# A change to a kernel

A Trainium2 kernel in raw Bass. Each change is traced through the code before it is run; then its result is given, and at the end why.

## The inputs

The reference program's inputs, by name, type and shape:

~~~text
x: float32 [16, 256, 128]
ctx_768: float32 [16, 64, 96]
L0_attn_Wqkv: float32 [384, 128]
L0_attn_Wout: float32 [128, 128]
L0_attn_bout: float32 [128]
L0_xattn_Wq: float32 [128, 128]
L0_xattn_Wk: float32 [96, 128]
L0_xattn_Wv: float32 [96, 128]
L0_xattn_Wo: float32 [128, 128]
L0_xattn_bo: float32 [128]
L0_ffn_gate_w: float32 [64, 128]
L0_ffn_gate_b: float32 [64]
L0_ffn_w1: float32 [64, 88, 128]
L0_ffn_w2: float32 [64, 128, 88]
L0_ffn_w3: float32 [64, 88, 128]
L0_ffn_ws1: float32 [176, 128]
L0_ffn_ws2: float32 [128, 176]
L0_ffn_ws3: float32 [176, 128]
L1_attn_W_qkv: float32 [128, 3072]
L1_attn_b_qkv: float32 [3072]
L1_attn_W_out: float32 [1024, 128]
L1_attn_b_out: float32 [128]
L1_xattn_Wq: float32 [128, 1024]
L1_xattn_Wk: float32 [96, 1024]
L1_xattn_Wv: float32 [96, 1024]
L1_xattn_Wo: float32 [1024, 128]
L1_xattn_bo: float32 [128]
L1_ffn_router_prob: float32 [4, 256, 4]
L1_ffn_norm_w: float32 [128]
L1_ffn_norm_b: float32 [128]
L1_ffn_q_w: float32 [128, 128]
L1_ffn_q_b: float32 [128]
L1_ffn_k_w: float32 [128, 128]
L1_ffn_k_b: float32 [128]
L1_ffn_v_w: float32 [128, 128]
L1_ffn_v_b: float32 [128]
L1_ffn_o_w: float32 [128, 128]
L1_ffn_o_b: float32 [128]
~~~

## The kernel

This version passes the check below. Parts that the changes do not touch are left out, as marked.

~~~python
import numpy as np
import concourse.bass as bass
from concourse import mybir
from contextlib import ExitStack
FP32 = mybir.dt.float32
BF16 = mybir.dt.bfloat16
I32 = mybir.dt.int32
U32 = mybir.dt.uint32
ALU = mybir.AluOpType
ACT = mybir.ActivationFunctionType
AX = mybir.AxisListType
SEQS, T, D = 16, 256, 128
TOK = SEQS * T
CTX, DC = 64, 96
E, TOPK, CAP = 64, 6, 64
FI = 88
EPS = 1e-5
ROUNDS = CAP // 8
XW = D + E
BIG = 3.0e38
AB = (0, 1)
ITERS = SEQS // 2
class Attn:
    def __init__(self, name, heads, dh, ctx=False, causal=None, scale=None):
        self.name, self.heads, self.dh, self.ctx, self.causal = name, heads, dh, ctx, causal
        self.scale = scale
        self.big = dh == 64
        self.per = 32 // dh if not self.big else 0
        self.keys = CTX if ctx else T
# ... lines 30 to 34 left out
NESTED = [(e, D >> e) for e in range(4)]
S_STEPS = {L0: [(jp, kind) for jp in range(2) for kind in ("low", "high0", "high1")],
           L0X: [0], L1: list(range(8)), L1X: [0, 1],
           L1F: [(jp, qtile) for jp in range(2) for qtile in range(2)]}
ROUNDS_T = {L0: 4, L0X: 1, L1: 4, L1X: 2, L1F: 2}
def woven(*rows):
    spread = [((n + 0.5) / len(row), r, step) for r, row in enumerate(rows) for n, step in enumerate(row)]
    return [step for _, _, step in sorted(spread, key=lambda x: x[:2])]
def context_steps(a, s):
    return [("K", a, s, 0), ("CK", a, s, 0), ("V", a, s, 0)]
# ... lines 45 to 48 left out
        first = st("Q", 0, 1) + st("K", 0, 1) + st("C", 0)
# ... lines 50 to 58 left out
def head_steps(a, s):
    out = []
    for g in range(ROUNDS_T[a]):
        out += [("T", a, s, g, k) for k in range(2 if a is L1 else 1)]
        if g:
            out.append(("P", a, s, g - 1))
    return out + [("P", a, s, ROUNDS_T[a] - 1)]
def tail_steps(a, s, meanwhile=()):
    if a.big:
        out = [("D", a, s, 0), *meanwhile, ("B", a, s, 0), ("B", a, s, 1), ("W", a, s, 0), ("W", a, s, 1)]
    else:
        out = [("A1", a, s, 0), *meanwhile, ("A2", a, s, 0), ("W", a, s, 0)]
    return out + [("L", a, s, 0)]
def phase1_streams():
    main = lambda s: (project_steps(L0, s) + head_steps(L0, s) + tail_steps(L0, s, context_steps(L0X, s))
                      + [("XT", L0X, s, 0)] + project_steps(L0X, s) + head_steps(L0X, s) + tail_steps(L0X, s))
    router = lambda s: ([("XT", "R", s, 0)] + [(k, "R", s, 0) for k in ("R1", "RN", "R2", "R3")]
                        + ([("RL", "R", s, i) for i in range(4)] if s == 1 else []))
    return [main(s) for s in AB] + [router(s) for s in AB]
def phase3_streams():
    front = lambda s: [("Z", "F", s, 0), ("Y", "F", s, 0), ("L", "F", s, 0), ("XT", L1, s, 0)]
    main = lambda s: (project_steps(L1, s) + head_steps(L1, s)
                      + tail_steps(L1, s, context_steps(L1X, s))
                      + [("XT", L1X, s, 0)] + project_steps(L1X, s) + head_steps(L1X, s) + tail_steps(L1X, s)
                      + [("XT", L1F, s, 0)] + project_steps(L1F, s) + head_steps(L1F, s) + tail_steps(L1F, s))
    return [main(s) for s in AB] + [front(s) for s in AB]
TURNS1 = ("A B A B A C A4 B A2 B A2 C B2 A D A B C A D B A2 D B C B4 D A B C A B D B D A2 B A B A2 D B A B A "
          "B2 A B D A B A2 B4 A B2 A D A B2 A B2 A2 B2 A")
TURNS3 = ("A B5 A B A2 B A3 B A2 B2 A B A B A B A2 B2 A B A B A B A B A D B2 A B2 A B A B2 A B A B D A2 B2 D "
          "A2 B A D B A B C A B C B C B2 A2 B3 C A B5 A B A B A B2 A4 B5 A2 B2 A3 B A B A5 B2 A2 B2 A4 B4 A B "
          "A B A B A B A B5 A2 B A B2 A3 B A2 B A7 B A3")
AHEAD1, AHEAD3 = (36, 31, 0, 0), (43, 46, 4, 4)
def interleaved(streams, turns, aheads):
    at = [n % len(stream) for n, stream in zip(aheads, streams)]
    out = []
    for turn in turns.split():
        k = "ABCD".index(turn[0])
        for _ in range(int(turn[1:] or 1)):
            out.append((streams[k][at[k]], 1 if at[k] < aheads[k] else 0))
            at[k] = (at[k] + 1) % len(streams[k])
    assert sorted(map(str, out)) == sorted(str((step, 1 if i < n else 0)) for stream, n in zip(streams, aheads)
                                           for i, step in enumerate(stream))
    return out
UNIT_BANK = (0, 2, 4, 5, 6, 7)
UNITS = len(UNIT_BANK)
RINGS = {"p1": {"Q": (0, 1), "O": (2, 3), "M": (4, 5)},
         "p3": {"Q": (0, 1), "O": (2,), "D": (3,), "M": (4, 5)}}
def fills(step):
    kind, a = step[0], step[1]
    if kind == "S":
        return ["Q"]
    if kind == "T":
        return ["Q"] if a.big else ["Q", "Q"]
    if kind == "P":
        sums = ["D"] if a.big and step[3] == 0 else []
        if a is L1:
            return sums + ["O"]
        if a is L1X:
            return sums + ["O", "M"]
        return ["O"] if step[3] == 0 else []
    if kind == "B":
        return ["Q"]
    if kind in ("D", "L", "C", "CK", "RN", "RL", "Z", "Y") or kind == "W" and step[3]:
        return []
    return ["M"]
class Ledger:
    def __init__(self, tag, steps):
        self.use, self.per, self.ahead = {}, [0] * UNITS, dict(steps)
        rings = RINGS[tag]
        turn = {k: 0 for k in rings}
        for step, _ in steps:
            for i, kind in enumerate(fills(step)):
                ring = rings[kind]
                b = ring[turn[kind] % len(ring)]
                turn[kind] += 1
                self.use[step, i] = (b, self.per[b])
                self.per[b] += 1
    def same_unit(self, fill, other):
        return self.use[fill][0] == self.use[other][0]
def decoder_program(nc, inp, out):
    ctx = ExitStack()
    with ctx:
        def sb(name, shape, dt=FP32):
            return ctx.enter_context(nc.sbuf_tensor(name, shape, dt))
        def sem(name):
            return ctx.enter_context(nc.semaphore(name))
        def pair(name, shape, dt=FP32):
            return [sb(f"{name}{s}", shape, dt) for s in AB]
        flat = lambda t: t.rearrange("p a b -> p (a b)")
        xg = nc.dram_tensor("xg", [TOK, XW], FP32, kind="Internal").ap()
        zd = nc.dram_tensor("zd", [TOK * TOPK, D], FP32, kind="Internal").ap()
        xz = nc.dram_tensor("xz", [TOK, D], FP32, kind="Internal").ap()
        xtd = nc.dram_tensor("xtd", [SEQS * D, T], FP32, kind="Internal").ap()
        ident = sb("ident", [128, 128])
        ident_b = sb("ident_b", [128, 128], BF16)
        neg_ident = sb("neg_ident", [128, 128], BF16)
        ident_inf = sb("ident_inf", [128, 128], BF16)
        ident_add = sb("ident_add", [128, 128], BF16)
        tri_s = sb("tri_s", [128, 3, 128], BF16)
        tri_t = sb("tri_t", [128, 4, 128], BF16)
        full_mask = sb("full_mask", [128, 1], BF16)
        sel_h = sb("sel_h", [128, 16, 128], BF16)
        head_mask = sb("head_mask", [128, 24])
        slot_mask = sb("slot_mask", [128, 6])
        ones_g = sb("ones_g", [128, 2, 4, 32])
        ones_x = sb("ones_x", [128, 2, 4, 32])
        spread_b = sb("spread_b", [128, 8, 128], BF16)
        part_cols = sb("part_cols", [128, 2])
        upper = sb("upper", [128, 64])
        upper_b = sb("upper_b", [128, 64], BF16)
        w0_qkv = sb("w0_qkv", [128, 384])
        w0_o = sb("w0_o", [128, 128])
        b0_o = sb("b0_o", [128, 128])
        wx_q = sb("wx_q", [128, 128])
        wx_kv = sb("wx_kv", [DC, 256])
        bx_o = sb("bx_o", [128, 128])
        gate_w = sb("gate_w", [128, E])
        gate_b = sb("gate_b", [128, E])
        ws13 = sb("ws13", [128, 4, FI])
        ws2 = sb("ws2", [FI, 2, 128])
        w_late = sb("w_late", [128, 9216])
        w1_qkv = w_late[:, 0:3072]
        w1x_q = w_late[:, 3072:4096]
# ... lines 182 to 263 left out
        psum = ctx.enter_context(nc.psum_tensor("psum", [128, 8, 512], FP32))
# ... lines 265 to 269 left out
        class Sync:
            def __init__(self, tag):
                n = lambda name: [sem(f"{tag}_{name}{s}") for s in AB]
                self.full = [sem(f"{tag}_full{b}") for b in range(UNITS)]
                self.free = [sem(f"{tag}_free{b}") for b in range(UNITS)]
                self.x_in = n("x_in")
                self.ctx_in = n("ctx_in")
                self.x_ready = n("x_ready")
                self.res_ready = n("res_ready")
                self.moments_ready = n("moments_ready")
                self.eps_added = n("eps_added")
                self.stats_ready = n("stats_ready")
                self.rstd_ready = n("rstd_ready")
                self.q16 = n("q16")
                self.k_masked = n("k_masked")
                self.k16 = n("k16")
                self.rec_ready = n("rec_ready")
                self.out_done = n("out_done")
                if tag == "p1":
                    self.r_neg = n("r_neg")
                    self.r_link = n("r_link")
                    self.r_masked = n("r_masked")
                    self.r_keyed = n("r_keyed")
                    self.key_moved = n("key_moved")
                    self.xt_kept = n("xt_kept")
                    self.sorted = sem(f"{tag}_sorted")
                else:
                    self.r_split = n("r_split")
                    self.r_parts = n("r_parts")
                    self.x_normed = n("x_normed")
                    self.f_link = n("f_link")
                    self.once_added = n("once_added")
                    self.scaled = n("scaled")
                    self.f_moments_ready = n("f_moments_ready")
                    self.f_rstd_ready = n("f_rstd_ready")
                    self.f_x_ready = n("f_x_ready")
                    self.routed_in = n("routed_in")
        p1, p3 = Sync("p1"), Sync("p3")
        LNS = {("p1", L0): 0, ("p1", L0X): 1,
               ("p3", L1): 0, ("p3", L1X): 1, ("p3", L1F): 2}
        LN_PER = {"p1": 2, "p3": 3}
        ATTN = {("p1", L0): 0, ("p1", L0X): 1, ("p3", L1): 0, ("p3", L1X): 1, ("p3", L1F): 2}
        ATTN_PER = {"p1": 2, "p3": 3}
        CASTS_Q = {L0: 1, L0X: 2, L1: 1, L1X: 3, L1F: 5}
        CASTS_K = {L0: 1, L0X: 2, L1: 1, L1X: 3, L1F: 4}
        CASTS_PER = {("p1", "q"): 2, ("p3", "q"): 5, ("p1", "k"): 2, ("p3", "k"): 4}
        NARROW = {L0: 1, L0X: 2, L1F: 1}
        NARROW_PER = {"p1": 2, "p3": 1}
        plan = {"p1": interleaved(phase1_streams(), TURNS1, AHEAD1),
                "p3": interleaved(phase3_streams(), TURNS3, AHEAD3)}
        def carry_wait(eng):
            eng.sem_inc(passed, 1)
        ledger = {tag: Ledger(tag, steps) for tag, steps in plan.items()}
        sync = {"p1": p1, "p3": p3}
        class View:
            def __init__(self, tag, it, later=0):
                self.tag, self.it, self.later, self.y = tag, it, later, sync[tag]
            def at(self, per, n):
                return self.it * per + (self.later * per + n)
            def unit_at(self, step, i, extra):
                b, n = ledger[self.tag].use[step, i]
                per = ledger[self.tag].per[b]
                return self.it * per + ((self.later + 1 - ledger[self.tag].ahead[step]) * per + n + extra)
            def may_fill(self, step, i=0):
                return self.free(step, i), self.unit_at(step, i, 1)
            def filled(self, step, i=0):
                return self.full(step, i), self.unit_at(step, i, 1)
            def drained(self, step, i=0):
                return self.free(step, i), self.unit_at(step, i, 2)
            def follows(self, step, other, i=0, j=0):
                return ledger[self.tag].same_unit((step, i), (other, j))
            def bank(self, step, i=0):
                return psum[:, UNIT_BANK[ledger[self.tag].use[step, i][0]], :]
            def pair(self, step, i=0):
                b = UNIT_BANK[ledger[self.tag].use[step, i][0]]
                return psum[:, b:b + 2, :]
            def full(self, step, i=0):
                return self.y.full[ledger[self.tag].use[step, i][0]]
            def free(self, step, i=0):
                return self.y.free[ledger[self.tag].use[step, i][0]]
            def ln(self, which):
                return self.at(LN_PER[self.tag], LNS[self.tag, which] + 1)
            def attn(self, a):
                return self.at(ATTN_PER[self.tag], ATTN[self.tag, a] + 1)
            def q_cast(self, a, half=0):
                return self.at(CASTS_PER[self.tag, "q"], CASTS_Q[a] + half)
            def k_cast(self, a, half=0):
                return self.at(CASTS_PER[self.tag, "k"], CASTS_K[a] + half)
            def narrow(self, a):
                return self.at(NARROW_PER[self.tag], NARROW[a])
            def wide(self, a):
                return self.at(2, ATTN[self.tag, a] + 1)
            def once(self):
                return self.at(1, 1)
            def first(self):
                return isinstance(self.it, int) and self.it < 0
        def previous_x(a):
            return {L0X: L0, "R": L0X, L1X: L1, L1F: L1X}[a]
        def x_source(tag, a, s):
            if a is L1:
                return x_ffn[s]
            if a == "R":
                return xs[s][:, :, 0:D]
            if a is L1F:
                return x_norm[s][:, :, :]
            return x_tok[s][:, :, :]
        def tri_queries(a):
            return 128 if a is L0 else 0
        rows64 = lambda n: slice(64 * n, 64 * n + 64)
        rows32 = lambda n: slice(32 * n, 32 * n + 32)
        def tensor_step(pe, v, step):
# ... lines 381 to 511 left out
            elif kind == "N":
# ... lines 513 to 521 left out
                else:
                    for n, t in enumerate((0, 1, 1) if a is L0 else (0, 1)):
                        for r in range(0, 128, 32):
                            last = mm(bank[r:r + 32, n * 128:(n + 1) * 128], peak[s][:, t, :], neg_ident[:, :],
                                      start=True, stop=True)
                last.then_inc(v.full(step), 1)
            elif kind == "T":
                g = step[3]
                if g == 0 and (a is not L1 or step[4] == 0):
                    pe.wait_ge(*v.drained(("N", a, s, 0)))
                    if not a.big:
                        pe.wait_ge(y.k_masked[s], v.narrow(a))
                pe.wait_ge(*v.may_fill(step))
                banks = v.pair(step)
                if a is L1:
# ... lines 537 to 547 left out
                    for u in range(2):
                        for w in range(2):
# ... lines 550 to 552 left out
                            last = mm(diagonal, ident_add[r, r], tri_t[r, 2 * u, :].unsqueeze(1).to_broadcast([64, 2, 128]),
                                      start=False, stop=True, skip_group_check=True)
                    last.then_inc(v.full(step), 1)
                elif a is L1X:
                    carry_wait(pe)
# ... lines 558 to 564 left out
                    for gg in range(2):
                        cols = slice(256 * gg, 256 * gg + 256)
                        for u, x, w in where:
                            r, o, c = slice(64 * u, 64 * u + 64), slice(64 * w, 64 * w + 64), 2 * (2 * g + gg) + x
                            last = mm(banks[o, x, cols], kx[s][r, c, :], qt[s][r, c, :],
                                      start=False, stop=True, skip_group_check=True)
                    last.then_inc(v.full(step), 1)
                else:
                    pe.wait_ge(*v.may_fill(step, 1))
                    quad = [(v.pair(step, j // 2)[:, j % 2, :], slice(32 * j, 32 * j + 32)) for j in range(4)]
                    if a is L0X:
# ... lines 576 to 579 left out
                        for i in range(2):
                            for j, (bank, r) in enumerate(quad):
                                last = mm(bank[64 * i:64 * i + 64, 0:256], km[a][s][r, i, :], qt[s][r, 0, :],
                                          start=False, stop=True, skip_group_check=True)
                                if i == 1 and j % 2 == 1:
                                    last.then_inc(v.full(step, j // 2), 1)
                    else:
                        for j, (bank, r) in enumerate(quad):
# ... lines 588 to 593 left out
                        for k in range(2):
                            q0 = k * tri_queries(a)
                            for j, (bank, r) in enumerate(quad):
# ... lines 597 to 599 left out
                                if a is L1F and k == 1 and j % 2 == 1:
                                    last.then_inc(v.full(step, j // 2), 1)
                        if a is L0:
                            for w in range(4):
                                for j, (bank, _) in enumerate(quad):
# ... lines 605 to 609 left out
                                    if w == 3 and j % 2 == 1:
                                        last.then_inc(v.full(step, j // 2), 1)
            elif kind == "P":
                g = step[3]
# ... lines 614 to 622 left out
                if a is L1:
                    slot = 4 * (g % 2)
                    o_fill, d_fill = (step, 1 if g == 0 else 0), (("P", a, s, 0), 0)
                    pe.wait_ge(*v.may_fill(*o_fill))
                    bank = v.bank(*o_fill)
                    for j in range(2):
                        for k in range(2):
                            for u in range(2):
                                h = 4 * g + 2 * j + u
                                last = mm(bank[64 * u:64 * u + 64, j * 256:(j + 1) * 256],
                                          v_big[s][:, k, h * 64:(h + 1) * 64],
                                          prob[s][:, slot + 2 * k + u, j * 256:(j + 1) * 256],
                                          start=(k == 0), stop=(k == 1))
                    last.then_inc(v.full(*o_fill), 1)
                    if g == 0:
                        pe.wait_ge(*v.may_fill(*d_fill))
                    sums = v.bank(*d_fill)
                    for k in range(2):
# ... lines 641 to 648 left out
                    if g == 3:
                        last.then_inc(v.full(*d_fill), 1)
                elif a is L1X:
                    n = 1 if g == 0 else 0
                    d_fill = ("P", a, s, 0), 0
                    for x in range(2):
                        pe.wait_ge(*v.may_fill(step, n + x))
                    carry_wait(pe)
                    for gg in range(2):
                        cols = slice(256 * gg, 256 * gg + 256)
                        for r, x, w in ((0, 0, 0), (1, 0, 1), (0, 1, 1), (1, 1, 0)):
# ... lines 660 to 662 left out
                            if gg == 1 and (x, w) in ((0, 1), (1, 0)):
                                last.then_inc(v.full(step, n + x), 1)
                    if g == 0:
                        pe.wait_ge(*v.may_fill(*d_fill))
                    sums = v.bank(*d_fill)
                    for gg in range(2):
# ... lines 669 to 674 left out
                    if g == 1:
                        last.then_inc(v.full(*d_fill), 1)
                else:
                    fill = ("P", a, s, 0), 0
                    if g == 0:
                        pe.wait_ge(*v.may_fill(*fill))
                    bank = v.bank(*fill)
                    slot = 4 * (g % 2)
# ... lines 683 to 700 left out
                    if g == ROUNDS_T[a] - 1:
                        last.then_inc(v.full(*fill), 1)
            elif kind == "A1":
                bank = v.bank(step)
                pe.wait_ge(*v.drained(("P", a, s, 0)))
                pe.wait_ge(*v.may_fill(step))
                for t in range(2):
                    for c in range(2):
                        last = nc.tensor.transpose(bank[:, 128 * (2 * t + c):128 * (2 * t + c) + 128],
                                                   heads_out[s][:, 256 * c + 128 * t:256 * c + 128 * t + 128], ident[:, :])
                last.then_inc(v.full(step), 1)
            elif kind == "A2":
                bank = v.bank(step)
                if not v.follows(step, ("A1", a, s, 0)):
                    pe.wait_ge(*v.drained(("A1", a, s, 0)))
                pe.wait_ge(*v.may_fill(step))
                for t in range(2):
                    last = nc.tensor.transpose(bank[:, 128 * t:128 * t + 128], att[s][:, t, :], ident[:, :])
                last.then_inc(v.full(step), 1)
            elif kind == "B":
                i, banks = step[3], v.pair(step)
                if i == 0:
                    pe.wait_ge(y.r_parts[s], v.wide(a))
                pe.wait_ge(*v.may_fill(step))
                for j in range(4):
                    last = mm(banks[:, j // 2, (j % 2) * 256:(j % 2) * 256 + 256], spread_b[:, 4 * i + j, :],
                              rdiag[s][:, :, :], start=True, stop=True)
                last.then_inc(v.full(step), 1)
            elif kind == "W":
                whole = ("W", a, s, 0)
                bank = v.bank(whole)
                before = ("B", a, s, step[3]) if a.big else ("A2", a, s, 0)
                if a.big or not v.follows(step, before):
                    pe.wait_ge(*v.drained(before))
                if step == whole:
                    pe.wait_ge(*v.may_fill(step))
                if a is L1F:
                    for e, m in NESTED:
                        p = 64 * (e % 2)
                        last = mm(bank[p:p + 64, (e // 2) * 128:(e // 2) * 128 + 128], att_t[s][:, 64 * e:64 * e + 64],
                                  wf_o[:, e, :], start=(e < 2), stop=True, skip_group_check=True)
                elif a.big:
                    w = {L1: w1_o, L1X: w1x_o}[a]
                    for t in range(2):
                        for u in range(4 * step[3], 4 * step[3] + 4):
                            last = mm(bank[:, t * 128:(t + 1) * 128], qt[s][:, u, t * 128:(t + 1) * 128], w[:, u, :],
                                      start=(u == 0 and t == 0), stop=(u == 7), skip_group_check=True)
                    if step == whole:
                        return
                else:
                    w = w0_o[:, :] if a is L0 else wx_o
                    for t in range(2):
                        last = mm(bank[:, t * 128:(t + 1) * 128], att_t[s][:, t * 128:(t + 1) * 128], w,
                                  start=True, stop=True)
                last.then_inc(v.full(whole), 1)
            elif kind == "R1":
                if not v.follows(step, ("XT", "R", s, 0)):
                    pe.wait_ge(*v.drained(("XT", "R", s, 0)))
                pe.wait_ge(*v.may_fill(step))
                bank = v.bank(step)
                for t in range(2):
                    last = mm(bank[:, t * E:(t + 1) * E], r_xt[s][:, t * 128:(t + 1) * 128], gate_w[:, :],
                              start=True, stop=True)
                last.then_inc(v.full(step), 1)
            elif kind == "R2":
                pe.wait_ge(y.r_masked[s], v.once())
                pe.wait_ge(*v.may_fill(step))
                bank = v.bank(step)
                for t in range(2):
                    last = mm(bank[halves[s], t * 128:(t + 1) * 128], r_mask[s][:, t, :], ident_b[:, :],
                              start=True, stop=True)
                last.then_inc(v.full(step), 1)
            elif kind == "R3":
                if not v.follows(step, ("R2", "R", s, 0)):
                    pe.wait_ge(*v.drained(("R2", "R", s, 0)))
                pe.wait_ge(*v.may_fill(step))
                carry_wait(pe)
                mm(v.bank(step)[halves[s], 0:256], upper_b[halves[s], :], r_maskt[s][halves[s], :],
                   start=True, stop=True).then_inc(v.full(step), 1)
        def absent_step(pe, v, step):
            for i in range(len(fills(step))):
                pe.wait_ge(*v.may_fill(step, i))
                pe.sem_inc(v.full(step, i), 1)
                pe.sem_inc(v.free(step, i), 1)
        def scalar_step(act, v, step):
            kind, a, s = step[0], step[1], step[2]
            y, copy = v.y, nc.scalar.copy
            if kind == "XT":
                if a == "R":
                    act.wait_ge(y.xt_kept[s], v.at(16, 1))
                act.wait_ge(*v.filled(step))
                bank = v.bank(step)
                if a is L1F:
                    for e, m in NESTED:
                        c = slice(64 * e, 64 * e + 64)
                        last = nc.scalar.activation(xt_nested[s][0:m, c], bank[0:m, c], ACT.Identity,
                                                    bias=bf_cols[0:m, 1:2], scale=bf_cols[0:m, 0:1])
                else:
                    last = copy(r_xt[s] if a == "R" else xt[s][:, :], bank[:, 0:256])
                last.then_inc(v.free(step), 1)
            elif kind == "Q":
                i, bank = step[3], v.bank(step)
                act.wait_ge(*v.filled(step))
                if a is L1 or a is L1F:
                    for j in range(2):
                        c = 2 * i + j
                        bias = b1_qk[:, c:c + 1] if a is L1 else bf_cols[:, 2 + j:3 + j]
                        last = nc.scalar.activation(qt[s][:, c, :], bank[:, j * 256:(j + 1) * 256], ACT.Identity,
                                                    bias=bias)
                elif a is L0X:
                    last = copy(qt[s][:, 0, :], bank[:, 0:256])
                else:
                    last = copy(flat(qt[s][:, 2 * i:2 * i + 2, :]), bank[:, :])
                last.then_inc(v.free(step), 1)
            elif kind == "K":
                i, bank = step[3], v.bank(step)
                act.wait_ge(*v.filled(step))
                if a is L1:
                    if i == 3:
                        act.wait_ge(y.res_ready[s], v.attn(L1))
                    for j in range(2):
                        c = 2 * i + j
                        last = nc.scalar.activation(kt[s][:, c, :], bank[:, j * 256:(j + 1) * 256], ACT.Identity,
                                                    bias=b1_qk[:, 8 + c:9 + c])
                elif a is L0X:
                    last = copy(kx0[s], bank[:, 0:CTX])
                else:
                    last = copy(flat(kx[s]), bank[:, :])
                last.then_inc(v.free(step), 1)
            elif kind == "C":
                half = step[3]
# ... lines 832 to 838 left out
                if a is L0 or a is L1F:
                    act.wait_ge(y.k_masked[s], v.narrow(a))
                    copy(flat(kb[s][:, 0:a.per, :]), flat(km[a][s])).then_inc(y.k16[s], 1)
            elif kind == "V" and a not in (L1, L1F):
                bank = v.bank(step)
# ... lines 844 to 853 left out
                else:
                    last = copy(flat(vx[s][:, :, :]), bank[:, :])
                last.then_inc(v.free(step), 1)
            elif kind == "N":
                act.wait_ge(*v.filled(step))
# ... lines 859 to 866 left out
                else:
                    n = 384 if a is L0 else 256
                    last = copy(shift_n[s][:, 0:n], bank[:, 0:n])
                last.then_inc(v.free(step), 1)
            elif kind == "T":
                g = step[3]
# ... lines 873 to 878 left out
                for i in range(len(fills(step))):
                    act.wait_ge(*v.filled(step, i))
                    nc.scalar.activation(prob[s][:, slot + 2 * i:slot + 2 * i + 2, 0:n], v.pair(step, i)[:, :, 0:n], ACT.Exp,
                                         scale=a.scale).then_inc(v.free(step, i), 1)
            elif kind == "P":
                g = step[3]
                if a is L1:
                    fill = step, 1 if g == 0 else 0
                    act.wait_ge(*v.filled(*fill))
                    copy(flat(qt[s][:, 2 * g:2 * g + 2, :]), v.bank(*fill)).then_inc(v.free(*fill), 1)
                elif a is L1X:
                    units = qt[s][:, 4 * g:4 * g + 4, :].rearrange("p (g x) t -> p x g t", x=2)
# ... lines 891 to 895 left out
                elif g == ROUNDS_T[a] - 1:
                    fill = ("P", a, s, 0), 0
                    act.wait_ge(*v.filled(*fill))
                    copy(heads_out[s], v.bank(*fill)).then_inc(v.free(*fill), 1)
            elif kind == "A2":
                act.wait_ge(*v.filled(step))
                copy(att_t[s], v.bank(step)[:, 0:256]).then_inc(v.free(step), 1)
            elif kind == "R1":
                act.wait_ge(y.r_neg[s], v.once())
                for t in range(2):
                    last = nc.scalar.activation(r_exp[s][:, t, :], v.bank(step)[:, t * E:(t + 1) * E], ACT.Exp,
                                                bias=r_col[s][:, t:t + 1], accum_out=r_col[s][:, 2 + t:3 + t])
                last.then_inc(v.free(step), 1)
            elif kind == "R2":
                act.wait_ge(*v.filled(step))
                copy(r_maskt[s][halves[s], :], v.bank(step)[halves[s], 0:256]).then_inc(v.free(step), 1)
        def layer_norm_sums(dve, v, s, which, src):
            y = v.y
            for t in range(2):
                last = nc.vector.bn_stats(stats[s][:, t, :], src[:, t, :])
            last.then_inc(y.stats_ready[s], 1)
            dve.wait_ge(y.stats_ready[s], v.ln(which))
            carry_wait(dve)
            for t in range(2):
                last = nc.vector.bn_aggr(moments[s][:, t, :], stats[s][:, t, :])
            last.then_inc(y.moments_ready[s], 1)
# ... lines 922 to 935 left out
        def vector_step(dve, v, step):
# ... lines 937 to 959 left out
            elif kind == "V" and a in (L1, L1F):
# ... lines 961 to 966 left out
                else:
                    for t in range(2):
                        last = tt(va_f[s][:, t, :, 0:16], bank[:, t * 128:(t + 1) * 128].rearrange("p (h d) -> p h d", h=8),
                                  bf_v[:, :].rearrange("p (h d) -> p h d", h=8), ALU.add)
                last.then_inc(v.free(step), 1)
            elif kind == "S":
                which, banks, pk = S_STEPS[a][step[3]], v.pair(step), peak[s]
# ... lines 974 to 977 left out
                elif a is L1X:
                    mine = slice(8 * which, 8 * which + 8)
                    for u in range(2):
                        dst = pk[:, :, mine].rearrange("p t (c u) -> p u t c", u=2)[:, u, :, :]
                        src = banks[:, u, :].rearrange("p (t c k) -> p t c k", t=2, c=4)
                        last = nc.vector.tensor_reduce(dst, src, axis=AX.X, op=ALU.max)
                    last.then_inc(v.free(step), 1)
                    return
                elif a is L0X:
                    dst, src = pk[:, :, 0:8], banks.rearrange("p t (h k) -> p t h k", h=8)
                else:
# ... lines 989 to 995 left out
                    else:
                        i0 = 0 if part == "high0" else 2
                        dst = pk[:, 1, 8 * jp:8 * jp + 8].rearrange("p (j i) -> p j i", j=2)[:, :, i0:i0 + 2]
                        src = banks.rearrange("p j (i k) -> p j i k", i=2)
                nc.vector.tensor_reduce(dst, src, axis=AX.X, op=ALU.max).then_inc(v.free(step), 1)
            elif kind == "D":
                fill = ("P", a, s, 0), 0
                dve.wait_ge(*v.filled(*fill))
                r, part = rsum[s][:, :], rpart[s][:, :]
                split = nc.vector.scalar_tensor_tensor
                nc.vector.reciprocal(r, v.bank(*fill)[:, 0:128]).then_inc(v.free(*fill), 1)
                dve.wait_ge(*v.drained(*fill))
                for i in range(2):
# ... lines 1009 to 1018 left out
            elif kind == "B":
# ... lines 1020 to 1026 left out
                unit = flat(qt[s][:, 4 * i:4 * i + 4, :])
                tt(unit, unit, flat(v.pair(step)), ALU.mult).then_inc(v.free(step), 1)
            elif kind == "A1":
                dve.wait_ge(*v.filled(step))
# ... lines 1031 to 1035 left out
                tt(dst, by_head[:, :, 0:a.dh], rec[s][:, 0:n].unsqueeze(2).to_broadcast([128, n, a.dh]),
                   ALU.mult).then_inc(v.free(step), 1)
            elif kind == "W" and (step[3] or not a.big):
                step = ("W", a, s, 0)
                dve.wait_ge(*v.filled(step))
                dve.wait_ge(y.res_ready[s], v.attn(a))
                tt(summed[s][:, :, :], v.bank(step)[:, 0:256].rearrange("p (t d) -> p t d", t=2), x_res[s][:, :, :],
                   ALU.add).then_inc(v.free(step), 1)
                dve.wait_ge(*v.drained(step))
                layer_norm_sums(dve, v, s, a, summed[s])
# ... lines 1046 to 1069 left out
                def linked(ins):
                    link[0] += 1
                    ins.then_inc(y.r_link[s], 1)
                    dve.wait_ge(y.r_link[s], v.at(7, link[0]))
                    carry_wait(dve)
# ... lines 1075 to 1091 left out
            elif kind == "R3":
# ... lines 1093 to 1097 left out
                dve.wait_ge(zeroed, 24 * 16)
                tt(new, v.bank(step)[rows, 0:256], token_key[rows, :], ALU.add).then_inc(v.free(step), 1)
                dve.wait_ge(*v.drained(step))
                tt(new, new, r_maskt[s][rows, :], ALU.mult).then_inc(y.r_keyed[s], 1)
# ... lines 1102 to 1181 left out
        def load1(sp, seq, s):
            row = lambda name: inp[name][bass.ds(seq, 1), :, :]
            sp.dma_start(x_in[s], row("x").rearrange("o (t p) d -> p (o t) d", p=128)).then_inc(p1.x_in[s], 16)
            sp.dma_start(xt_in[s], row("xT").rearrange("o d t -> d (o t)")).then_inc(p1.x_in[s], 16)
        def load_context(sp, y, seq, s):
            sp.dma_start(ctx_t[s][:, :, :], inp["ctxT2"][bass.ds(seq, 1), :, :].rearrange(
                "o d (a k) -> d (o a) k", a=2)).then_inc(y.ctx_in[s], 16)
        def load3(sp, seq, s):
            sp.dma_start(x3_in[s][:, :, :], xz[bass.ds(seq * T, T), :].rearrange(
                "(t p) w -> p t w", p=128)).then_inc(p3.x_in[s], 16)
        def load_routed(sp, seq, s):
            sp.dma_start(routed[s].rearrange("p t k d -> p t (k d)"), zd[bass.ds(seq * T * TOPK, T * TOPK), :].rearrange(
                "(t p k) d -> p t (k d)", p=128, k=TOPK)).then_inc(p3.routed_in[s], 16)
# ... lines 1195 to 1218 left out
        def run_transfers(sp, tag):
            def body(it, aheads, left=ITERS):
                for step, ahead in plan[tag]:
                    if ahead in aheads:
                        transfer_step(sp, View(tag, it, ahead), step, left > ahead + 1)
            body(-1, (1,))
            with sp.Fori(0, ITERS - 2) as it:
                body(it, (0, 1))
            body(ITERS - 2, (0, 1), 2)
            body(ITERS - 1, (0,), 1)
        NB, CHUNKS, HALVES = 8, 4, 2 * SEQS
# ... lines 1230 to 1248 left out
        def shared_tokens(k):
            return f_xt[k // 16][:, 128 * (k % 16):128 * (k % 16) + 128]
        XT_BANK, UP_BANKS, Y_BANK, F_BANKS, Z_BANK = 0, (2, 3, 4), 6, (1, 5), 7
        merged = sem("merged")
        sort_link = sem("sort_link")
        final_ready = sem("final_ready")
        slots_full = sem("slots_full")
        rows_ready = sem("rows_ready")
        w13_in = sem("w13_in")
        w3_in = sem("w3_in")
        w2_in = [sem(f"w2_in{p}") for p in AB]
        gathered = [sem(f"gathered{c}") for c in range(CHUNKS)]
        scattered = sem("scattered")
        e_xt_full = sem("e_xt_full")
        e_xt_ready = sem("e_xt_ready")
        e_h_full = sem("e_h_full")
        e_act = sem("e_act")
        e_link = sem("e_link")
        e_h_ready = sem("e_h_ready")
        e_y_full = sem("e_y_full")
        e_y_ready = sem("e_y_ready")
        scores_ready = sem("scores_ready")
        f_xt_in = [sem(f"f_xt_in{q}") for q in range(4)]
        f_h_full = sem("f_h_full")
        f_tanh = sem("f_tanh")
        f_link = sem("f_link")
        f_h_ready = sem("f_h_ready")
        f_z_full = sem("f_z_full")
        f_z_out = sem("f_z_out")
        f_stored = [sem(f"f_stored{p}") for p in AB]
        p3_ready = sem("p3_ready")
        def expert_steps():
            half = iter(range(2, HALVES))
            def shared(n):
                out = []
                for k in [k for _, k in zip(range(n), half)]:
                    out += [("F2", k - 2), ("F1", k)]
                return out
            out = [("merge", 0), ("F1", 0), ("F1", 1), ("slots", 0)] + shared(10)
            for c in range(CHUNKS):
                out += [("XT", c, 0)] + shared(1) + [("XT", c, 1)] + shared(1) + [("UP", c)] + shared(1)
                out += [("DOWN", c, 0)] + shared(1) + [("DOWN", c, 1)] + shared(1)
            return out + shared(HALVES) + [("F2", HALVES - 2), ("F2", HALVES - 1)]
        def experts_tensor(pe):
            mm = nc.tensor.matmul
            for b in range(UNITS):
                pe.wait_ge(p1.free[b], ITERS * ledger["p1"].per[b] + 1)
            for step in expert_steps():
                kind, c = step[0], step[1]
                if kind == "merge":
                    pe.wait_ge(p1.sorted, ITERS * 2 * ROUNDS + 1)
                    for u in AB:
                        last = mm(psum[0:E, Y_BANK, CAP * u:CAP * u + CAP], ident[:, E * u:E * u + E], lists,
                                  start=True, stop=True)
                    last.then_inc(merged, 1)
                elif kind == "slots":
                    pe.wait_ge(final_ready, 1)
                    for u in AB:
                        last = mm(psum[64 * u:64 * u + 64, Y_BANK, 0:32], final, ident[0:E, u:E:2], start=True, stop=True)
                    last.then_inc(slots_full, 1)
                elif kind == "F1":
                    if c % 8 == 0:
                        pe.wait_ge(f_xt_in[c // 8], 16)
                    if c >= 2:
                        pe.wait_ge(f_h_ready, c - 1)
                    for i in range(4):
                        last = mm(psum[0:FI, F_BANKS[c % 2], 128 * i:128 * i + 128], ws13[:, i, :], shared_tokens(c),
                                  start=True, stop=True)
                    last.then_inc(f_h_full, 1)
                elif kind == "F2":
                    pe.wait_ge(f_h_ready, c + 1)
                    if c % 2 == 0 and c:
                        pe.wait_ge(f_z_out, c // 2)
                    z = psum[:, Z_BANK, 128 * (c % 2):128 * (c % 2) + 128]
                    for i in AB:
                        mm(z, f_hid[c % 2][:, i, :], ws2[:, i, :], start=(i == 0), stop=False)
                    mm(z, shared_tokens(c), ident[:, :], start=False, stop=True).then_inc(f_z_full, 1)
                elif kind == "XT":
                    if step[2] == 0:
                        pe.wait_ge(gathered[c], 16 * NB)
                    if c or step[2]:
                        pe.wait_ge(e_xt_ready, 2 * c + step[2])
                    for n in range(4):
                        last = mm(psum[:, XT_BANK, n * 128:n * 128 + 128], e_x[c][:, 4 * step[2] + n, 0:D], ident[:, :],
                                  start=True, stop=True)
                    last.then_inc(e_xt_full, 1)
                elif kind == "UP":
                    pe.wait_ge(e_xt_ready, 2 * c + 2)
                    if c == 0:
                        pe.wait_ge(w13_in, 32)
                        pe.wait_ge(w3_in, 16)
                    for n in range(NB):
# ... lines 1341 to 1395 left out
            def linked(ins):
                links[0] += 1
                ins.then_inc(sort_link, 1)
                dve.wait_ge(sort_link, links[0])
# ... lines 1400 to 1451 left out
        def experts_pool(pool):
            pool.wait_ge(rows_ready, 1)
            pool.wait_ge(zeroed, 24 * 16)
            for q in AB:
                pool.wait_ge(p1.out_done[q], ITERS * 16 + 1)
            for c in range(CHUNKS):
                for n in range(NB):
# ... lines 1459 to 1472 left out
        def experts_transfers(sp):
            for q in AB:
                sp.wait_ge(p1.xt_kept[q], ITERS * 16 + 1)
            for q in range(4):
                sp.dma_start(f_xt[q // 2][:, 1024 * (q % 2):1024 * (q % 2) + 1024].rearrange("d (n t) -> d n t", n=4),
                             xtd[4 * q * D:4 * q * D + 4 * D, :].rearrange("(n d) t -> d n t", d=D)).then_inc(f_xt_in[q], 16)
            for q in AB:
                sp.wait_ge(p1.r_keyed[q], ITERS)
            sp.dma_start(e_w3[0], inp["w3T"][:, 0:32, :]).then_inc(w3_in, 16)
            for p in AB:
# ... lines 1483 to 1518 left out
        def dram(name):
            if isinstance(name, tuple):
                return inp[name[0]].rearrange("(j u e) o -> u j e o", u=2, e=16)[name[1]]
            if name in ("L1_Wout", "L1_Wo"):
                return inp[name].rearrange("(c p) o -> p c o", p=128)
            return inp[name]
        block = ctx.enter_context(nc.Block())
        @block.sync
        def _(sp):
            for s in AB:
                for sems in (p1.out_done, p1.key_moved, p1.xt_kept, p3.out_done):
                    sp.sem_inc(sems[s], 1)
            for dst, name in consts:
                sp.dma_start(dst, dram(name)).then_inc(consts_in, 16)
            for s in AB:
                load1(sp, s, s)
                load_context(sp, p1, s, s)
            sp.wait_ge(cleared, 1)
            for dst, name in loads1:
                sp.dma_start(dst, dram(name)).then_inc(weights1_in, 16)
            for dst, name in small3:
                sp.dma_start(dst, dram(name)).then_inc(weights_in, 16)
            for e, m in NESTED:
                p = 64 * (e % 2)
                o_w = inp["o_w"].rearrange("(j i d) o -> i j d o", i=2, d=16)
                sp.dma_start(wf_o[0:max(16, m // 2), e, 0:m], o_w[0, 0:max(1, m // 32), :, 0:m]).then_inc(weights_in, 16)
                if m > 16:
                    sp.dma_start(wf_o[64:64 + m // 2, e, 0:m], o_w[1, 0:m // 32, :, 0:m]).then_inc(weights_in, 16)
                sp.dma_start(bf_o[p:p + 64, e // 2, 0:m], inp["o_b"][p:p + 64, 0:m]).then_inc(weights_in, 16)
            sp.wait_ge(zero_filled, 1)
            zrows = zd.rearrange("(n p r) d -> n p (r d)", p=128, r=8)
            for n in range(24):
                sp.dma_start(zrows[n], zeros).then_inc(zeroed, 16)
            sp.dma_start(e_w1, inp["w1T"]).then_inc(w13_in, 16)
            sp.dma_start(e_w3[1], inp["w3T"][:, 32:64, :]).then_inc(w13_in, 16)
            run_transfers(sp, "p1")
            experts_transfers(sp)
            for p in AB:
                sp.wait_ge(f_stored[p], 16 * SEQS // 2)
            for s in AB:
                load3(sp, s, s)
                load_context(sp, p3, s, s)
            sp.wait_ge(scattered, 4 * 16 * NB)
            for s in AB:
                load_routed(sp, s, s)
            run_transfers(sp, "p3")
            for s in AB:
                sp.wait_ge(p3.out_done[s], ITERS * 16 + 1)
        N3 = len(small3) + len(late3) + len(wide3) + 3 * len(NESTED) - 1
        def run_phase(eng, tag, do_step):
            def body(it, aheads):
                for step, ahead in plan[tag]:
                    if ahead in aheads:
                        do_step(eng, View(tag, it, ahead), step)
                    elif do_step is tensor_step:
                        absent_step(eng, View(tag, it, ahead), step)
            body(-1, (1,))
            with eng.Fori(0, ITERS - 1) as it:
                body(it, (0, 1))
            body(ITERS - 1, (0,))
        @block.tensor
        def _(pe):
            pe.wait_ge(consts_ready, 1)
            pe.wait_ge(weights1_in, 16 * len(loads1))
            run_phase(pe, "p1", tensor_step)
            experts_tensor(pe)
            pe.wait_ge(p3_ready, 1)
            run_phase(pe, "p3", tensor_step)
        @block.scalar
        def _(act):
            for dst, src in moved:
                act.dma_start(dst, src).then_inc(consts_in, 16)
            act.wait_ge(consts_ready, 1)
            run_phase(act, "p1", scalar_step)
            experts_scalar(act)
            act.wait_ge(p3_ready, 1)
            run_phase(act, "p3", scalar_step)
        @block.vector
        def _(dve):
            for y in (p1, p3):
                for b in range(UNITS):
                    dve.sem_inc(y.free[b], 1)
            dve.sem_inc(p1.sorted, 1)
            ms, cp, ts = nc.vector.memset, nc.vector.tensor_copy, nc.vector.tensor_scalar
            ms(wf_o[:, :, :], 0.0)
            for s in AB:
                ms(shift[s][:, :, :], 0.0)
                ms(rdiag[s][:, :, :], 0.0)
                ms(xt_nested[s][:, :], 0.0)
                ms(peak[s][:, :, :], 0.0)
                ms(r_sel[s], BIG)
                ms(va0[s], 0.0)
                ms(va_x[s], 0.0)
            ms(bf_o[:, :, :], 0.0).then_inc(cleared, 1)
            ms(zeros, 0.0).then_inc(zero_filled, 1)
            dve.wait_ge(cleared, 1)
            for s in AB:
                ms(va0[s][:, :, :, 8:9], 1.0)
                ms(va0[s][:, :, :, 40:41], 1.0)
                for i in range(2):
                    ms(va_x[s][64 * i:64 * i + 64, :, 32 * i + 16:32 * i + 17], 1.0)
            ms(full_mask[:, :], -250.0)
            dve.wait_ge(consts_in, 16 * (len(consts) + len(moved)))
            ts(tri_s[:, 0, :], tri[:, 0:128], -250.0, None, ALU.mult)
            ts(tri_t[:, 0, :], tri[:, 128:256], -250.0, None, ALU.mult)
# ... lines 1624 to 1649 left out
            last.then_inc(consts_ready, 1)
            dve.wait_ge(weights1_in, 16 * len(loads1))
            run_phase(dve, "p1", vector_step)
            experts_vector(dve)
# ... lines 1654 to 1658 left out
        def _(pool):
            nc.gpsimd.memset(eps[:, 0:2], EPS)
            nc.gpsimd.memset(eps[:, 2:4], EPS * EPS)
            nc.gpsimd.memset(power[:, :], -0.5)
            nc.gpsimd.memset(scale_v[:, :], 1.0 + EPS)
            pool.wait_ge(weights1_in, 16 * len(loads1))
            run_phase(pool, "p1", pool_step)
            experts_pool(pool)
            pool.wait_ge(p3_ready, 1)
            run_phase(pool, "p3", pool_step)
# ... lines 1669 to 1714 left out
def kernel(**inputs):
# ... lines 1716 to 1720 left out
    for name, a in {**laid_out(given), **constants()}.items():
        a = np.ascontiguousarray(a)
        arrays[f"in_{name}"] = a
        args[name] = nc.dram_tensor(f"in_{name}", a.shape, mybir.dt.from_np(a.dtype), kind="ExternalInput").ap()
    out = nc.dram_tensor("out", (SEQS, T, D), FP32, kind="ExternalOutput").ap()
# ... lines 1726 to 1729 left out
~~~

## The check

Each version is built for the chip and then run in the instruction-level simulator with its race detector on. The run must end, and the outputs must be finite and agree with the reference within bounds. A version can fail by a data race, a semaphore race, a deadlock, NaN or inf, wrong values, a read of memory that it has not written, or a refusal by the build. The simulator fills memory that was never written with NaN and refuses most reads of bytes that still belong to an earlier tile.

## Change 1, to the kernel above

~~~diff
--- before.py
+++ after.py
@@ -124,15 +124,18 @@
 class Ledger:
     def __init__(self, tag, steps):
         self.use, self.per, self.ahead = {}, [0] * UNITS, dict(steps)
+        self.last = [0] * UNITS
         rings = RINGS[tag]
         turn = {k: 0 for k in rings}
-        for step, _ in steps:
+        for step, ahead in steps:
             for i, kind in enumerate(fills(step)):
                 ring = rings[kind]
                 b = ring[turn[kind] % len(ring)]
                 turn[kind] += 1
                 self.use[step, i] = (b, self.per[b])
                 self.per[b] += 1
+                if not ahead:
+                    self.last[b] = self.per[b]
     def same_unit(self, fill, other):
         return self.use[fill][0] == self.use[other][0]
 def decoder_program(nc, inp, out):
@@ -777,11 +780,24 @@
                 carry_wait(pe)
                 mm(v.bank(step)[halves[s], 0:256], upper_b[halves[s], :], r_maskt[s][halves[s], :],
                    start=True, stop=True).then_inc(v.full(step), 1)
-        def absent_step(pe, v, step):
-            for i in range(len(fills(step))):
-                pe.wait_ge(*v.may_fill(step, i))
-                pe.sem_inc(v.full(step, i), 1)
-                pe.sem_inc(v.free(step, i), 1)
+        class Absent:
+            def __init__(self, pe, v):
+                self.pe, self.v, self.first, self.count = pe, v, {}, [0] * UNITS
+            def leave_out(self, step):
+                for i in range(len(fills(step))):
+                    unit = ledger[self.v.tag].use[step, i][0]
+                    if not self.count[unit]:
+                        self.first[unit] = step, i
+                    self.count[unit] += 1
+            def pass_on(self, unit):
+                if self.count[unit]:
+                    self.pe.wait_ge(*self.v.may_fill(*self.first[unit]))
+                    self.pe.sem_inc(self.v.y.full[unit], self.count[unit])
+                    self.pe.sem_inc(self.v.y.free[unit], self.count[unit])
+                    self.count[unit] = 0
+            def before(self, step):
+                for i in range(len(fills(step))):
+                    self.pass_on(ledger[self.v.tag].use[step, i][0])
         def scalar_step(act, v, step):
             kind, a, s = step[0], step[1], step[2]
             y, copy = v.y, nc.scalar.copy
@@ -1292,7 +1308,7 @@
         def experts_tensor(pe):
             mm = nc.tensor.matmul
             for b in range(UNITS):
-                pe.wait_ge(p1.free[b], ITERS * ledger["p1"].per[b] + 1)
+                pe.wait_ge(p1.free[b], ITERS * ledger["p1"].per[b] + ledger["p1"].last[b] + 1)
             for step in expert_steps():
                 kind, c = step[0], step[1]
                 if kind == "merge":
@@ -1567,11 +1583,18 @@
         N3 = len(small3) + len(late3) + len(wide3) + 3 * len(NESTED) - 1
         def run_phase(eng, tag, do_step):
             def body(it, aheads):
+                left = 1 - aheads[0]
+                absent = Absent(eng, View(tag, it, left))
                 for step, ahead in plan[tag]:
                     if ahead in aheads:
+                        if do_step is tensor_step:
+                            absent.before(step)
                         do_step(eng, View(tag, it, ahead), step)
                     elif do_step is tensor_step:
-                        absent_step(eng, View(tag, it, ahead), step)
+                        absent.leave_out(step)
+                if left == 0:
+                    for unit in range(UNITS):
+                        absent.pass_on(unit)
             body(-1, (1,))
             with eng.Fori(0, ITERS - 1) as it:
                 body(it, (0, 1))
~~~

### Trace

1. The diff, hunk by hunk.
   - `Ledger` gains `last[b]`, the per-plan fill count of unit b just after its last fill by a step with `ahead` 0.
   - `absent_step` is replaced by class `Absent`. It counts left-out fills per unit and, on `pass_on`, does one `wait_ge` on `free`, then `sem_inc` of `full` and `free` by the count.
   - `experts_tensor` waits for `p1.free[b]` at `ITERS*per + last + 1` instead of `ITERS*per + 1`.
   - `run_phase.body` builds an `Absent`, calls `before(step)` ahead of each real tensor step and `leave_out` for absent ones, and passes the remainder on at the end only if `left == 0`.
   - No tile, bank or operand changes; the semaphores touched are `full` and `free` of both phases.

2. Base numbers. `free[b]` starts at 1 from `dve.sem_inc(y.free[b], 1)`, and `full[b]` at 0. `unit_at` gives `it*per + (later+1-ahead)*per + n + extra`. In body -1 a real step (later 1, ahead 1) gives `n + extra`. A left-out step (later 0, ahead 0) gives the same. In the last body, it = 7, a real step (0, 0) gives `8*per + n + extra`, and a left-out one (1, 1) the same. Every body therefore has the base `(it+1)*per`.

3. Does `Absent` get the right view? `left = 1 - aheads[0]`. For `(1,)` it is 0, and the absent steps have ahead 0. For `(0,)` it is 1, and the absent steps have ahead 1. Both agree with step 2. For `(0, 1)` left is 1, but nothing is left out, so all counts stay 0 and no instruction is emitted in the `Fori` body. Vector, scalar and pool also build the object; it only stores values, and their branches never call it.

4. Body -1 by hand, on a unit with plan fills n = 0..4 absent, 5 real, 6 and 7 absent. `before` of step 5 emits `wait free >= 1` (met by the initial increment), `full += 5` and `free += 5`, leaving full 5 and free 6. The real fill waits `free >= 6`, its matmul makes full 6, its reader waits `full >= 6` and makes free 7. At the end `first` is fill 6: wait `free >= 7`, then full 8 and free 9. With per = 8, body 0 fill 0 waits `8 + 0 + 1 = 9`. The handover is exact.

5. Can a jump of more than one meet some other wait early? A waiter on `full >= 6` must have passed before free reached 7, because the drain follows its read. The jump comes only after that wait. `drained` of fill 5 asks 7, always first reached by the fill's own reader. A fill read by two engines is R1. There `act.wait_ge(y.r_neg[s], v.once())` stands before the draining activation; the RN lines on the vector side are left out. A pass after the drain leaves the printed chain intact.

6. Is a sequencer increment ordered against the matmul's increment of the same `full`? The Trainium skill's PSUM page warns that a sequencer instruction can fire while a matmul is in flight. Here the pass first waits `may_fill(first)`, which needs the previous fill drained by a reader that saw its completion. A real fill coming after is issued behind the `sem_inc`. No overlap remains.

7. Fills kept open over several steps: P g=0 opens and the last P closes; W 0 opens and W 1 closes. `fills` returns nothing for later members, so `before` does nothing there. Could the end of body -1 wait on an open fill whose closing step belongs to body 0? That needs an absent fill of the same unit later in the plan than the open one. In the `Fori` body that same fill would be real and would wait on a close that only comes in the next body. The passing loop would then block, so no such order exists in `TURNS1` or `TURNS3`.

8. Does moving the passes later make a cycle? Each pass waits for readers of a real fill already issued, or for a value that the initial increment already meets. The old wait stood earlier on the same queue with the same value. A later wait on tensor holds back nothing that the earlier one did not. The increments are also later, though. Who needs them? A real fill on the unit is preceded by its pass, and `filled` is asked only of real fills. A step that crosses the ahead border asks `it*per + n + 2`, a value of the previous body, which is complete up to fill n.

9. Last body, another unit, again with per = 8: fills 0..4 real, 5 absent, 6 real, 7 absent. Base 64, so free is 65 on entry. After 0..4 are drained free is 70. Before fill 6: wait `64 + 5 + 1 = 70`, free 71. Fill 6 waits 71, and its drain makes 72. Fill 7 is never passed. `last` is 7, so `experts_tensor` waits `8*8 + 7 + 1 = 72`, the exact final value. With `last` 0 the wait is 65, also met. A unit whose plan ends in a real fill has last = per and reaches `9*per + 1`, again equal.

10. Do the experts still get idle banks? The old trailing absent steps waited for the last reader. They are gone, but the new threshold covers every real fill of the last body, on all six units and so on all eight banks (units 0 and 1 hold pairs 0-1 and 2-3). XT_BANK 0, F_BANKS 1 and 5, UP_BANKS 2 to 4, Y 6 and Z 7 are first written after this loop. No bank conflict arises.

11. Which orders vanish inside the last body? Only waits deferred from an absent fill to the next real fill of the unit. Steps on other units in between lose that order. The printed tensor steps wait for their own inputs: `drained(("N",...))`, `k_masked`, `r_masked`, `drained(("R2",...))`. Where `follows` skips a wait, `may_fill(step)` on the same unit has a larger value, so an R3 after R2 is covered. Input waits in left-out tensor lines cannot be checked.

12. Operands: `sem_inc` takes a Python integer, above 1 now. The Trainium skill says compute semaphores go up by 1 but gives no refusal for a sequencer increment of several; `first[unit]` is a `(step, i)` pair and unpacks into `may_fill`. Left-out lines of the other expert functions could read `p1.free` or `p1.full`; none printed does. Phase 3 ends on `out_done`, so its unpassed tail is never asked for.

13. Weighing: no fault follows from the printed lines. The riskiest change is the missing tail of the last phase 1 body, closed by `ITERS * per + last + 1` matching the final count exactly (step 9). Residual doubt lies in a large `sem_inc` and in orders within left-out lines. The forecast is a pass.

Verdict before the run: it passes the check (chance of passing: 86 in 100).

### Result

The version passed the check. It also gave the right result on a Trainium2 chip.

## Why change 1 passed

A near version failed with a semaphore race:

~~~text
SemaphoreRace: PE (I-1904) increments semaphore 115:p1_free4 from 145 to 146 and is not ordered after DVE (I-7177)'s wait for it >= 145, which can be met by DVE (I-7173) (incremented it to 145) and also by this update: on hardware the wait may pass after either.
~~~

From that version to this one:

~~~diff
--- before.py
+++ after.py
@@ -125,7 +125,8 @@
     def __init__(self, tag, steps):
         self.use, self.per, self.ahead = {}, [0] * UNITS, dict(steps)
+        self.last = [0] * UNITS
         rings = RINGS[tag]
         turn = {k: 0 for k in rings}
-        for step, _ in steps:
+        for step, ahead in steps:
             for i, kind in enumerate(fills(step)):
                 ring = rings[kind]
@@ -134,4 +135,6 @@
                 self.use[step, i] = (b, self.per[b])
                 self.per[b] += 1
+                if not ahead:
+                    self.last[b] = self.per[b]
     def same_unit(self, fill, other):
         return self.use[fill][0] == self.use[other][0]
@@ -1306,5 +1309,5 @@
             mm = nc.tensor.matmul
             for b in range(UNITS):
-                pe.wait_ge(p1.free[b], ITERS * ledger["p1"].per[b] + 1)
+                pe.wait_ge(p1.free[b], ITERS * ledger["p1"].per[b] + ledger["p1"].last[b] + 1)
             for step in expert_steps():
                 kind, c = step[0], step[1]
@@ -1581,5 +1584,6 @@
         def run_phase(eng, tag, do_step):
             def body(it, aheads):
-                absent = Absent(eng, View(tag, it))
+                left = 1 - aheads[0]
+                absent = Absent(eng, View(tag, it, left))
                 for step, ahead in plan[tag]:
                     if ahead in aheads:
@@ -1589,6 +1593,7 @@
                     elif do_step is tensor_step:
                         absent.leave_out(step)
-                for unit in range(UNITS):
-                    absent.pass_on(unit)
+                if left == 0:
+                    for unit in range(UNITS):
+                        absent.pass_on(unit)
             body(-1, (1,))
             with eng.Fori(0, ITERS - 1) as it:
~~~

The easiest break is the threshold of the combined wait in the last body. `unit_at` returns `it * per + ((later + 1 - ahead) * per + n + extra)`. A left-out step there has ahead 1, so `later` must be 1 to give `8 * per + n + 1`. `left = 1 - aheads[0]` and `View(tag, it, left)` supply that 1; in body -1 the same expression gives 0, which its ahead-0 steps need.

The near version used `View(tag, it)`, so `later` was 0 and its last-body waits asked `7 * per + n + 1`, one whole `per` too low. PE could then add to `free` before the DVE reader had drained the previous fill. The message shows this: DVE waits for 145, meant to be met by its own increment, but PE's increment can supply the count too. The rule comes from the message: an increment must not be able to stand in for the one a wait expects. The old `absent_step` took `View(tag, it, ahead)` and passed with the right base.

The message does not name the `pass_on` call that made the PE increment. If a count is added in one step, the final loop does not fit: in the last body it leaves `free` at `9 * per + 1`, or one less while a drain is pending, and no whole `per` makes either 146. A `before` call in the last body fits. The final loop now runs only under `left == 0`. Without that tail in the last body, `ledger["p1"].last[b]` makes the experts wait for the last real drain.

The trace in hindsight. The forecast was right. Step 3 decided it, by matching `left` to the absent steps; step 5 states that a `drained` value is first reached by its own reader, and step 9 closes the tail count.
Step 3 is false in "their branches never call it": in body -1 the loop under `left == 0` calls `pass_on` on every engine, and emits nothing on the others because their counts are 0. Step 7 is false in "`fills` returns nothing for later members": a later P of L1 or L1X still fills an O unit (L1X also an M unit), so `before` can pass on those units; only the open sums fill is not listed again.
Step 11 is false in "Only waits deferred from an absent fill to the next real fill": fill 7 in step 9 has no later real fill, and its wait for 72 moves to `experts_tensor`. Step 11 is also false in "a larger value": if R3 directly follows R2 on a unit, both values are n + 2, equal and still sufficient.
The numbers of steps 4 and 9 recount correctly for their two invented units. The result settles the doubts on a `sem_inc` above 1 and on left-out tensor waits in steps 11 and 12, for this kernel.

To carry over. When per-step semaphore waits are merged into one per unit, recompute the threshold in the first and last bodies with the iteration offset of the skipped steps. If the trailing increments are dropped, check that the next phase waits for the last real drain.
